# A change to a kernel

A Trainium2 kernel in raw Bass. Each change is traced through the code before it is run; then its result is given, and at the end why.

## The inputs

From the reference program:

~~~python
kernel_name = 'mk_adj_resnorm_d2_adj_r2_ce7e87'
~~~

The reference program's inputs, by name, type and shape:

~~~text
x: float32 [128, 128, 512]
adj: float32 [128, 128, 128]
L0_gnn_Wq: float32 [512, 512]
L0_gnn_Wk: float32 [512, 512]
L0_gnn_Wv: float32 [512, 512]
L0_gnn_Wo: float32 [512, 512]
L1_gnn_router_w: float32 [512, 4]
L1_gnn_router_b: float32 [4]
L1_gnn_expert_w: float32 [4, 512, 512]
L1_gnn_bn_gamma: float32 [4, 512]
L1_gnn_bn_beta: float32 [4, 512]
~~~

## The kernel

This version passes the check below. Parts that the changes do not touch are left out, as marked.

~~~python
from contextlib import ExitStack
import concourse.bass as bass
from concourse import mybir
F32 = mybir.dt.float32
F32R = mybir.dt.float32r
U32 = mybir.dt.uint32
ALU = mybir.AluOpType
ACT = mybir.ActivationFunctionType
AX_X = mybir.AxisListType.X
P = 128
HEADS = 16
EPS = 1e-5
BIG = 3.0e38
UNROLL = 4
KEPT_EVERY = UNROLL
GROUP = 2
def passes(hi_a, lo_a, hi_b, lo_b):
    return ((hi_a, hi_b), (hi_a, lo_b), (lo_a, hi_b))
def is_kept(s):
    return s % KEPT_EVERY == KEPT_EVERY - 2
def attention_phase(nc, io, W_hi, W_lo, w_stage, expert_w_in, ident, x1_dram, B, D):
    C = D // P
    HD = D // HEADS
    HC = P // HD
    SCALE = float(D) ** -0.5
    GN = GROUP * P
    UNITS = 2 * C // GROUP
    AHEAD = 12
    Q, K, V, O = range(4)
    with ExitStack() as ctx:
        def sb(name, shape, dt=F32):
            return ctx.enter_context(nc.sbuf_tensor(name, shape, dt))
        def sem(name):
            return ctx.enter_context(nc.semaphore(name))
# ... lines 35 to 48 left out
        x1 = sb("x1", [P, UNROLL, D])
# ... lines 50 to 54 left out
        stats = sb("stats", [P, 2, 6])
        mean_var = sb("mean_var", [P, 2, 2])
        var_eps = sb("var_eps", [P, 2])
        rstd = sb("rstd", [P, 2])
        minus_half = sb("minus_half", [P, 1])
        bank = [ctx.enter_context(nc.psum_tensor(f"att_bank{i}", [P, D], F32)) for i in range(8)]
        BANK_A, BANK_B, BANK_O, BANK_WO = 4, 5, 6, 7
# ... lines 62 to 77 left out
        res_done, stats_done, mv_done, ve_done = sem("res_done"), sem("stats_done"), sem("mv_done"), sem("ve_done")
# ... lines 79 to 81 left out
        LAST = B - UNROLL
        def for_steps(eng, body):
            with eng.Fori(0, LAST // UNROLL) as i:
                for s in range(UNROLL):
                    body(i * UNROLL + s, s, i, False)
            for s in range(UNROLL):
                body(LAST + s, s, LAST // UNROLL, True)
        def exists(step, last, ahead):
            return not last or step + ahead < B
        block = ctx.enter_context(nc.Block())
        @block.sync
        def _(sp):
            def load_xt(g, p):
                sp.dma_start(xt_stage[:, p], io["x_t"][g]).then_inc(xt_in[p], 16)
            def load_w(n):
                sp.dma_start(w_stage[:, n % 2], io["w"][n]).then_inc(w_in[n], 16)
            load_xt(0, 0)
            load_w(Q)
            load_w(K)
            load_xt(1, 1)
            sp.dma_start(adj_nat[:, 0], io["adj"][0]).then_inc(adj_in[0], 16)
            for n in (V, O):
                sp.wait_ge(w_lo_done, n - 1)
                load_w(n)
            for s in range(1, UNROLL):
                sp.dma_start(adj_nat[:, s], io["adj"][s]).then_inc(adj_in[s], 16)
            for s in range(UNROLL):
                sp.dma_start(x_nat[:, s], io["x"][s]).then_inc(x_in[s], 16)
            for e in range(2):
                sp.wait_ge(w_lo_done, V + e + 1)
                sp.dma_start(w_stage[:, e], io["expert_w"][e].rearrange("(c p) k -> p c k", p=P))\
                  .then_inc(expert_w_in[e], 16)
            def body(t, s, i, last):
                if s % 2 == 0 and not last:
                    g = i * 2 + s // 2
                    sp.wait_ge(xt_lo_done, g + 1)
                    load_xt(g + 2, s // 2)
                if exists(t, last, UNROLL):
                    sp.wait_ge(bias_done, t + 1)
                    sp.dma_start(adj_nat[:, s], io["adj"][t + UNROLL]).then_inc(adj_in[s], 16)
                    sp.wait_ge(res_done, t + 2)
                    sp.dma_start(x_nat[:, s], io["x"][t + UNROLL]).then_inc(x_in[s], 16)
                sp.wait_ge(x1_done, t + 1)
                sp.dma_start(x1_dram[t], x1[:, s]).then_inc(x1_out[s], 16)
            for_steps(sp, body)
            for s in range(UNROLL):
                sp.wait_ge(x1_out[s], 16 * (B // UNROLL + 1))
# ... lines 129 to 278 left out
            def body(t, s, i, last):
                for c in (1, 3):
                    act.wait_ge(pt_ps, 4 * t + c + 1)
                    nc.scalar.activation(probs_t[:, c * D:(c + 1) * D], bank[c][:, :],
                                         ACT.Copy).then_inc(pt_odd, 1)
                act.wait_ge(pv_ps, t + 1)
                nc.scalar.activation(o_hi[:, :, :], bank[BANK_O][:, :].rearrange("p (c n) -> p c n", c=C),
                                     ACT.Copy).then_inc(o_hi_done, 1)
                if exists(t, last, 2):
                    copy_v(t + 2, (s + 2) % UNROLL, BANK_WO)
                ahead = s + 3
                for k, heads in ((0, range(0, 8)), (2, range(8, 14)), (None, range(14, HEADS))):
                    if exists(t, last, 1):
                        exps(t + 1, heads)
                    if exists(t, last, 3) and k is not None:
                        copy_qk(AHEAD + 4 * t + k, k, ahead % 2, (ahead // 2) % 2)
            for_steps(act, body)
        @block.vector
        def _(dve):
# ... lines 298 to 357 left out
            def body(t, s, i, last):
# ... lines 359 to 388 left out
                if more:
                    scales(t + 1, 0)
                dve.wait_ge(stats_done, t + 1)
                if exists(t, last, 3):
                    copy_qk(AHEAD + 4 * t + 1, 1, ahead % 2, (ahead // 2) % 2)
                nc.vector.bn_aggr(mean_var[:, s % 2], stats[:, s % 2]).then_inc(mv_done, 1)
                if more:
                    inverse(t + 1, 1)
# ... lines 397 to 401 left out
                nc.vector.tensor_scalar(var_eps[:, s % 2:s % 2 + 1], mean_var[:, s % 2, 1:2], EPS, None,
                                        ALU.add).then_inc(ve_done, 1)
                if more:
                    scales(t + 1, 2)
# ... lines 406 to 410 left out
                nc.vector.tensor_scalar(x1[:, s], res[:, s % 2], mean_var[:, s % 2, 0:1],
                                        rstd[:, s % 2:s % 2 + 1], ALU.subtract,
                                        ALU.mult).then_inc(x1_done, 1)
            for_steps(dve, body)
        @block.gpsimd
        def _(pool):
            for s in range(UNROLL):
                pool.sem_inc(x1_out[s], 16)
            nc.gpsimd.memset(minus_half[:, :], -0.5).then_inc(const_done, 1)
            nc.gpsimd.memset(ident[:, :], 0.0).then_inc(const_done, 1)
            pool.wait_ge(const_done, 2)
            nc.gpsimd.affine_select(out=ident[:, :], in_=ident[:, :], compare_op=ALU.not_equal, fill=1.0,
                                    base=0, pattern=[[-1, P]], channel_multiplier=1).then_inc(const_done, 1)
            def xt_low(g, p):
                pool.wait_ge(xt_hi_done, g + 1)
                nc.gpsimd.tensor_tensor(xt_lo[:, p], xt_stage[:, p], xt_hi[:, p].bitcast(F32),
                                        ALU.subtract).then_inc(xt_lo_done, 1)
            def normalise(t, c):
                pool.wait_ge(scale_done, C * t + c + 1)
                part = probs[:, c * D:(c + 1) * D].rearrange("p (h m) -> p h m", h=HC)
                by = row_scale[:, c * HC:(c + 1) * HC].unsqueeze(2).to_broadcast([P, HC, P])
                nc.gpsimd.tensor_tensor(part, part, by, ALU.mult).then_inc(probs_done, 1)
            xt_low(0, 0)
            xt_low(1, 1)
            for c in range(C):
                normalise(0, c)
            def body(t, s, i, last):
                if s % 2 and not last:
                    xt_low(i * 2 + s // 2 + 2, s // 2)
                if exists(t, last, 1):
                    normalise(t + 1, 0)
                    normalise(t + 1, 1)
                pool.wait_ge(ve_done, t + 1)
                nc.gpsimd.tensor_tensor(rstd[:, s % 2:s % 2 + 1], var_eps[:, s % 2:s % 2 + 1],
                                        minus_half[:, :], ALU.pow).then_inc(rstd_done, 1)
                if exists(t, last, 1):
                    normalise(t + 1, 2)
                    normalise(t + 1, 3)
            for_steps(pool, body)
def expert_phase(nc, io, W_hi, W_lo, w_stage, expert_w_in, ones, expert_row, kept, out_sum, out_sq,
                 x1_dram, y_dram, B, D, E):
    C = D // P
    HALF = C // 2
    ROUNDS = 2
    with ExitStack() as ctx:
        def sb(name, shape, dt=F32):
            return ctx.enter_context(nc.sbuf_tensor(name, shape, dt))
        def sem(name):
            return ctx.enter_context(nc.semaphore(name))
# ... lines 460 to 467 left out
        x1 = sb("g_x1", [P, UNROLL, D])
# ... lines 469 to 478 left out
        ps_y = [ctx.enter_context(nc.psum_tensor(f"ps_y{i}", [P, 2, D], F32)) for i in range(2)]
        ps_scores = ctx.enter_context(nc.psum_tensor("ps_scores", [1, E], F32))
        ps_o = [ctx.enter_context(nc.psum_tensor(f"ps_o{i}", [P, D], F32)) for i in range(2)]
        router_in = sem("router_in")
        e_hi_done, e_lo_done = sem("e_hi_done"), sem("e_lo_done")
        x1_in = [sem(f"g_x1_in{i}") for i in range(UNROLL)]
# ... lines 485 to 493 left out
        out_ps, out_done, sq_done = sem("out_ps"), sem("out_done"), sem("sq_done")
        filled, sum_done, sqsum_done = sem("filled"), sem("acc_sum_done"), sem("acc_sq_done")
        def for_steps(eng, body):
            def rounds(i, last):
                for n in range(ROUNDS):
                    for s in range(UNROLL):
                        r = i * ROUNDS + n
                        body(r * UNROLL + s, s, r, last, (n, s) == (ROUNDS - 1, UNROLL - 1))
            with eng.Fori(0, B // (ROUNDS * UNROLL) - 1) as i:
                rounds(i, False)
            rounds(B // (ROUNDS * UNROLL) - 1, True)
        def exists(step, last, ahead):
            return not last or step + ahead < B
        block = ctx.enter_context(nc.Block())
        @block.sync
        def _(sp):
            def load(t, s):
                sp.dma_start(x1[:, s], x1_dram[t]).then_inc(x1_in[s], 16)
                sp.dma_start(adj_t[:, s, 0:P], io["adj_t"][t]).then_inc(adj_in[s], 16)
            load(0, 0)
            sp.dma_start(router_w[:, :, :], io["router_w"].rearrange("(c p) e -> p c e", p=P)).then_inc(router_in, 16)
            sp.dma_start(router_b[:, :], io["router_b"].unsqueeze(0)).then_inc(router_in, 16)
            load(1, 1)
            for e in range(2, E):
                sp.dma_start(staged[e], io["expert_w"][e].rearrange("(c p) k -> p c k", p=P))\
                  .then_inc(expert_w_in[e], 16)
            for s in range(2, UNROLL):
                load(s, s)
            def body(t, s, i, last, ends):
                if exists(t, last, UNROLL):
                    sp.wait_ge(y_ps, t + 1)
                    load(t + UNROLL, s)
                if not is_kept(s):
                    sp.wait_ge(out_done, t + 3)
                    sp.dma_start(y_dram[t], out[:, s]).then_inc(out_stored[s], 16)
            for_steps(sp, body)
            for s in range(UNROLL):
                if not is_kept(s):
                    sp.wait_ge(out_stored[s], 16 * (B // UNROLL + 1))
        @block.tensor
        def _(pe):
            def y_product(t, s, rnd):
                pe.wait_ge(x1_in[s], rnd * 16 + 16)
                pe.wait_ge(adj_in[s], rnd * 16 + 16)
                pe.wait_ge(y_lo_done, t + 1)
                for c in range(C):
                    dst = ps_y[s % 2][:, c // HALF, c % HALF * (P + 1):(c % HALF + 1) * (P + 1)]
                    mm = pe.matmul(dst, x1[:, s, c * P:(c + 1) * P], adj_t[:, s, :], start=True, stop=True)
                mm.then_inc(y_ps, 1)
            def router_scores(t, s):
                pe.wait_ge(part_done, t + 1)
                pe.wait_ge(expert_done, t + 1)
                pe.matmul(ps_scores[:, :], ones[:, 0:1], part_score[:, :],
                          start=True, stop=True).then_inc(scores_ps, 1)
            def load_expert(t):
                return pe.value_load(expert_row[0:1, bass.ds(t, 1)], min_val=0, max_val=E - 1)
            def out_product(t, s, e):
                p = s % 2
                pe.wait_ge(y_lo_done, t + 3)
                pe.wait_ge(out_done, t + 1)
                of_expert = [w[:, bass.ds(e, 1)].rearrange("p a c n -> p (a c) n") for w in (W_hi, W_lo)]
                todo = [(a, w, k) for a, w in passes(y_hi, y_lo, *of_expert) for k in range(C)]
                for m, (a, w, k) in enumerate(todo):
                    mm = pe.matmul(ps_o[p][:, :], a[:, s, k * P:(k + 1) * P], w[:, k, :],
                                   start=m == 0, stop=m == len(todo) - 1)
                mm.then_inc(out_ps, 1)
            pe.wait_ge(filled, 5)
            pe.wait_ge(router_in, 32)
            for s in range(2):
                y_product(s, s, 0)
                router_scores(s, s)
            pe.wait_ge(e_lo_done, E)
            loaded = []
            def body(t, s, i, last, ends):
                pe.wait_ge(expert_done, t + 2)
                if exists(t, last, 2):
                    y_product(t + 2, (s + 2) % UNROLL, i + (s + 2) // UNROLL)
                out_product(t, s, loaded.pop() if loaded else load_expert(t))
                if not ends:
                    pe.wait_ge(expert_done, t + 3)
                    loaded.append(load_expert(t + 1))
                if exists(t, last, 2):
                    router_scores(t + 2, (s + 2) % UNROLL)
            for_steps(pe, body)
        @block.scalar
        def _(act):
            def y_high(t, s):
                act.wait_ge(y_ps, t + 1)
                nc.scalar.activation(halves_of(y_hi, s), y_of(s)[0], ACT.Copy).then_inc(y_hi_done, 1)
            def cut_weights(e):
                act.wait_ge(expert_w_in[e], 16)
                nc.scalar.activation(W_hi[:, e], staged[e], ACT.Copy).then_inc(e_hi_done, 1)
            cut_weights(0)
            cut_weights(1)
            for s in range(2):
                y_high(s, s)
            for e in range(2, E):
                cut_weights(e)
            def body(t, s, i, last, ends):
                if exists(t, last, 2):
                    y_high(t + 2, (s + 2) % UNROLL)
                act.wait_ge(out_done, t + 3)
                act.wait_ge(sqsum_done, t + 1)
                nc.scalar.activation(sq[:, s % 2], out[:, s], ACT.Square).then_inc(sq_done, 1)
            for_steps(act, body)
        @block.vector
        def _(dve):
            def y_low(t, s):
# ... lines 602 to 604 left out
                nc.vector.tensor_tensor(halves_of(y_lo, s), y_of(s)[0], halves_of(y_hi, s).bitcast(F32),
                                        ALU.subtract).then_inc(y_lo_done, 1)
            def part_scores(t, s):
                dve.wait_ge(node_sum_done, t + 1)
                nc.vector.tensor_tensor(products[:, :, :],
                                        node_sum[:, s, :].unsqueeze(1).to_broadcast([P, E, C]),
                                        router_w[:, :, :].rearrange("p c e -> p e c"),
                                        ALU.mult).then_inc(products_done, 1)
                dve.wait_ge(products_done, t + 1)
                nc.vector.tensor_reduce(part_score[:, :], products[:, :, :], AX_X, ALU.add).then_inc(part_done, 1)
            def route(t):
                dve.wait_ge(scores_ps, t + 1)
                nc.vector.scalar_tensor_tensor(out=scores[:, 0:E], in0=ps_scores[:, :], scalar=1.0 / P,
                                               in1=router_b[:, :], op0=ALU.mult,
                                               op1=ALU.add).then_inc(scores_done, 1)
                dve.wait_ge(scores_done, t + 1)
                dve.sem_inc(route_go, 1)
                nc.vector.max(best[:, :], scores[:, :]).then_inc(best_done, 1)
                dve.wait_ge(best_done, t + 1)
                dve.sem_inc(route_go, 1)
# ... lines 625 to 631 left out
            def rest_of_weights(e):
                dve.wait_ge(e_hi_done, e + 1)
                nc.vector.tensor_tensor(W_lo[:, e], staged[e], W_hi[:, e].bitcast(F32),
                                        ALU.subtract).then_inc(e_lo_done, 1)
            rest_of_weights(0)
            rest_of_weights(1)
# ... lines 638 to 645 left out
            def body(t, s, i, last, ends):
                if exists(t, last, 2):
                    y_low(t + 2, (s + 2) % UNROLL)
                    part_scores(t + 2, (s + 2) % UNROLL)
                if is_kept(s - 1):
                    dve.wait_ge(out_done, t + 2)
                    nc.vector.tensor_copy(kept[:, bass.ds(i, 1), :].rearrange("p a n -> p (a n)"),
                                          out[:, s - 1]).then_inc(kept_done, 1)
                dve.wait_ge(out_ps, t + 1)
                if is_kept(s):
                    dve.wait_ge(kept_done, i + 1)
                else:
                    dve.wait_ge(out_stored[s], i * 16 + 16)
                dve.wait_ge(sum_done, t + 1)
                nc.vector.tensor_copy(out[:, s], ps_o[s % 2][:, :]).then_inc(out_done, 1)
                if exists(t, last, 2):
                    route(t + 2)
            for_steps(dve, body)
        @block.gpsimd
        def _(pool):
            nc.gpsimd.memset(scores[:, :], -BIG).then_inc(filled, 1)
            nc.gpsimd.memset(ones[:, :], 1.0).then_inc(filled, 1)
            nc.gpsimd.memset(adj_t[:, :, P:P + 1], 1.0).then_inc(filled, 1)
            for s in range(UNROLL):
                pool.sem_inc(out_stored[s], 16)
            pool.sem_inc(sum_done, UNROLL)
            pool.sem_inc(sqsum_done, 2)
            nc.gpsimd.memset(out_sum[:, :, :], 0.0).then_inc(filled, 1)
            nc.gpsimd.memset(out_sq[:, :, :], 0.0).then_inc(filled, 1)
            pool.wait_ge(filled, 5)
            def body(t, s, i, last, ends):
                pool.wait_ge(expert_done, t + 2)
                e = pool.value_load(expert_row[0:1, bass.ds(t, 1)], min_val=0, max_val=E - 1)
                pool.wait_ge(out_done, t + 3)
                pool.wait_ge(sum_done, t + UNROLL)
                acc = out_sum[:, bass.ds(e, 1), :].rearrange("p a n -> p (a n)")
                nc.gpsimd.tensor_tensor(acc, acc, out[:, s], ALU.add).then_inc(sum_done, 1)
                pool.wait_ge(sq_done, t + 1)
                pool.wait_ge(sqsum_done, t + 2)
                acc = out_sq[:, bass.ds(e, 1), :].rearrange("p a n -> p (a n)")
                nc.gpsimd.tensor_tensor(acc, acc, sq[:, s % 2], ALU.add).then_inc(sqsum_done, 1)
            for_steps(pool, body)
def norm_phase(nc, io, ident, ones, expert_row, kept, out_sum, out_sq, x1_dram, y_dram, out_dram, B, D, E):
    C = D // P
    N = E * C
    RING = 8
    QUADS = RING // UNROLL
    SUMS = 4
    LOW = slice(32, 64)
    with ExitStack() as ctx:
        def sb(name, shape, dt=F32):
            return ctx.enter_context(nc.sbuf_tensor(name, shape, dt))
        def sem(name):
            return ctx.enter_context(nc.semaphore(name))
        gamma, beta = sb("gamma", [P, N]), sb("beta", [P, N])
        expert_f, is_expert = sb("expert_f", [1, B]), sb("is_expert", [1, E, B])
        graphs = sb("graphs", [1, E])
        rows_of, inv_count = sb("rows_of", [P, E]), sb("inv_count", [P, E])
        mean, msq, mean2 = sb("bn_mean", [P, N]), sb("bn_msq", [P, N]), sb("bn_mean2", [P, N])
        var_eps, inv = sb("bn_var_eps", [P, N]), sb("bn_inv", [P, N])
        half_n, half_u = sb("half_n", [P, N]), sb("half_u", [P, UNROLL])
        mul_col, m_mul, add_col = sb("mul_col", [P, N]), sb("m_mul", [P, N]), sb("add_col", [P, N])
        diag = sb("diag", [P, 2, N, P])
        mul_row, add_row = sb("mul_row", [P, E, D]), sb("add_row", [P, E, D], F32R)
        pick = sb("pick", [P, P], F32R)
        y = sb("n_y", [P, RING, D])
        x1 = sb("n_x1", [P, RING, D])
        z = sb("n_z", [P, RING, D])
        outs = sb("n_out", [P, RING, D])
        stats = sb("n_stats", [P, UNROLL, 6])
        m_diff, m_sum, v_sum = sb("m_diff", [P, UNROLL]), sb("m_sum", [P, UNROLL]), sb("v_sum", [P, UNROLL])
        m_diff2, v_eps = sb("m_diff2", [P, UNROLL]), sb("v_eps", [P, UNROLL])
        ve, nm = sb("n_ve", [P, 2, UNROLL]), sb("n_nm", [P, 2, UNROLL])
        rstd, nb = sb("n_rstd", [P, 2, UNROLL]), sb("n_nb", [P, 2, UNROLL])
        ps_cols = ctx.enter_context(nc.psum_tensor("ps_cols", [P, 2, N], F32))
        ps_count = ctx.enter_context(nc.psum_tensor("ps_count", [P, E], F32))
        ps_z = [ctx.enter_context(nc.psum_tensor(f"ps_z{i}", [P, D], F32)) for i in range(SUMS)]
        ps_rows = [ctx.enter_context(nc.psum_tensor(f"ps_rows{i}", [P, D], F32)) for i in range(2)]
        gb_in, cols_ps, step, inv_done = sem("gb_in"), sem("cols_ps"), sem("bn_step"), sem("bn_inv_done")
        eq_done, count_ps = sem("eq_done"), sem("count_ps")
        halves, diag_done, rows_ps, rows_done = sem("halves"), sem("diag_done"), sem("rows_ps"), sem("rows_done")
        y_in = [sem(f"n_y_in{i}") for i in range(RING)]
        x1_in = [sem(f"n_x1_in{i}") for i in range(RING)]
        stored = [sem(f"stored{i}") for i in range(RING)]
        scaled_done, sum_ps, z_done = sem("scaled_done"), sem("n_sum_ps"), sem("z_done")
        add_hi_done, picks = sem("add_hi_done"), sem("picks")
        stats_done, mv_done, ve_done = sem("n_stats_done"), sem("n_mv_done"), sem("n_ve_done")
        rstd_done, nb_done, out_done = sem("n_rstd_done"), sem("nb_done"), sem("n_out_done")
        ROUNDS = B // RING
        def for_steps(eng, body):
            with eng.Fori(0, ROUNDS - 1) as i:
                for s in range(RING):
                    body(i * RING + s, s, i, False)
            for s in range(RING):
                body((ROUNDS - 1) * RING + s, s, ROUNDS - 1, True)
        block = ctx.enter_context(nc.Block())
        @block.sync
        def _(sp):
            sp.dma_start(gamma[:, :], io["gamma"]).then_inc(gb_in, 16)
            sp.dma_start(beta[:, :], io["beta"]).then_inc(gb_in, 16)
            def load(t, s):
                if not is_kept(s):
                    sp.dma_start(y[:, s], y_dram[t]).then_inc(y_in[s], 16)
                sp.dma_start(x1[:, s], x1_dram[t]).then_inc(x1_in[s], 16)
            for s in range(RING):
                load(s, s)
            def body(t, s, i, last):
                if not last:
                    sp.wait_ge(z_done, t + 1 + RING)
                    load(t + RING, s)
            for_steps(sp, body)
        @block.tensor
        def _(pe):
            for w, acc in enumerate((out_sum, out_sq)):
                for e in range(E):
                    for c in range(C):
                        mm = pe.matmul(ps_cols[:, w, e * C + c:e * C + c + 1], acc[:, e, c * P:(c + 1) * P],
                                       ones[:, 0:1], start=True, stop=True)
            mm.then_inc(cols_ps, 1)
            pe.wait_ge(step, 3)
            pe.matmul(ps_count[:, :], ones[0:1, :], graphs[:, :], start=True, stop=True).then_inc(count_ps, 1)
            for w in range(2):
                pe.wait_ge(diag_done, w + 1)
                for e in range(E):
                    n = w * E + e
                    if n >= 2:
                        pe.wait_ge(rows_done, n - 1)
                    for c in range(C):
                        mm = pe.matmul(ps_rows[n % 2][:, c * P:(c + 1) * P], ones[:, :],
                                       diag[:, w, e * C + c, :], start=True, stop=True)
                    mm.then_inc(rows_ps, 1)
            pe.wait_ge(picks, 3)
            pe.wait_ge(rows_done, 2 * E)
            def body(t, s, i, last):
                e = pe.value_load(expert_row[0:1, bass.ds(t, 1)], min_val=0, max_val=E - 1)
                pe.wait_ge(scaled_done, t + 1)
                pe.wait_ge(z_done, t + RING - SUMS + 1)
                dst = ps_z[s % SUMS][:, :]
                pe.matmul(dst, ident[:, :], y[:, s], start=True, stop=False)
                pe.matmul(dst, pick[:, :], add_row[:, bass.ds(e, 1), :].rearrange("p a n -> p (a n)"),
                          start=False, stop=True).then_inc(sum_ps, 1)
            for_steps(pe, body)
        @block.vector
        def _(dve):
            count = [0]
            def chain(instruction):
                count[0] += 1
                instruction.then_inc(step, 1)
                dve.wait_ge(step, count[0])
            by_expert = "p (e c) -> p e c"
            over = inv_count[:, :].unsqueeze(2).to_broadcast([P, E, C])
            chain(nc.vector.tensor_copy(expert_f[:, :], expert_row[:, :]))
            for e in range(E):
                ins = nc.vector.tensor_scalar(is_expert[:, e, :], expert_f[:, :], float(e), None, ALU.is_equal)
                if e < E - 1:
                    ins.then_inc(eq_done, 1)
            dve.wait_ge(eq_done, E - 1)
            chain(ins)
            chain(nc.vector.tensor_reduce(graphs[:, :], is_expert[:, :, :], AX_X, ALU.add))
            dve.wait_ge(count_ps, 1)
            chain(nc.vector.tensor_scalar(rows_of[:, :], ps_count[:, :], float(P), 1.0, ALU.mult, ALU.max))
            chain(nc.vector.reciprocal(inv_count[:, :], rows_of[:, :]))
            dve.wait_ge(cols_ps, 1)
            chain(nc.vector.tensor_tensor(mean[:, :].rearrange(by_expert, e=E),
                                          ps_cols[:, 0, :].rearrange(by_expert, e=E), over, ALU.mult))
            chain(nc.vector.tensor_tensor(msq[:, :].rearrange(by_expert, e=E),
                                          ps_cols[:, 1, :].rearrange(by_expert, e=E), over, ALU.mult))
            chain(nc.vector.tensor_tensor(mean2[:, :], mean[:, :], mean[:, :], ALU.mult))
            chain(nc.vector.scalar_tensor_tensor(out=var_eps[:, :], in0=msq[:, :], scalar=EPS, in1=mean2[:, :],
                                                 op0=ALU.add, op1=ALU.subtract))
            dve.wait_ge(gb_in, 32)
            dve.wait_ge(inv_done, 1)
            chain(nc.vector.tensor_tensor(mul_col[:, :], inv[:, :], gamma[:, :], ALU.mult))
            chain(nc.vector.tensor_tensor(m_mul[:, :], mean[:, :], mul_col[:, :], ALU.mult))
            chain(nc.vector.tensor_tensor(add_col[:, :], beta[:, :], m_mul[:, :], ALU.subtract))
            for w, col in enumerate((mul_col, add_col)):
                nc.vector.tensor_tensor(diag[:, w], ident[:, :].unsqueeze(1).to_broadcast([P, N, P]),
                                        col[:, :].unsqueeze(2).to_broadcast([P, N, P]),
                                        ALU.mult).then_inc(diag_done, 1)
            for e in range(E):
                dve.wait_ge(rows_ps, e + 1)
                nc.vector.tensor_copy(mul_row[:, e, :], ps_rows[e % 2][:, :]).then_inc(rows_done, 1)
            for e in range(E):
                dve.wait_ge(add_hi_done, e + 1)
                nc.vector.tensor_tensor(add_row[LOW, e, :], ps_rows[e % 2][LOW, :],
                                        add_row[LOW, e, :].bitcast(F32), ALU.subtract).then_inc(rows_done, 1)
            def body(t, s, i, last):
                if s % 2 == 0:
                    return
                pair = ((t - 1, s - 1), (t, s))
                for n, place in pair:
                    dve.wait_ge(sum_ps, n + 1)
                    dve.wait_ge(x1_in[place], i * 16 + 16)
                    dve.wait_ge(out_done, n + 1)
                    nc.vector.scalar_tensor_tensor(out=z[:, place], in0=ps_z[place % SUMS][:, :], scalar=0.0,
                                                   in1=x1[:, place], op0=ALU.max,
                                                   op1=ALU.add).then_inc(z_done, 1)
                for n, place in pair:
                    dve.wait_ge(z_done, n + 1 + RING)
                    nc.vector.bn_stats(stats[:, place % UNROLL], z[:, place]).then_inc(stats_done, 1)
                if s % UNROLL == UNROLL - 1:
                    u = s // UNROLL
                    r = i * QUADS + u
                    dve.wait_ge(stats_done, t + 1)
                    nc.vector.tensor_tensor(m_diff[:, :], stats[:, :, 1], stats[:, :, 4],
                                            ALU.subtract).then_inc(mv_done, 1)
                    nc.vector.tensor_tensor(m_sum[:, :], stats[:, :, 1], stats[:, :, 4],
                                            ALU.add).then_inc(mv_done, 1)
                    nc.vector.tensor_tensor(v_sum[:, :], stats[:, :, 2], stats[:, :, 5],
                                            ALU.add).then_inc(mv_done, 1)
                    dve.wait_ge(mv_done, r * 5 + 3)
                    nc.vector.scalar_tensor_tensor(out=m_diff2[:, :], in0=m_diff[:, :], scalar=0.25,
                                                   in1=m_diff[:, :], op0=ALU.mult,
                                                   op1=ALU.mult).then_inc(mv_done, 1)
                    nc.vector.tensor_scalar(v_eps[:, :], v_sum[:, :], 1.0 / D, EPS, ALU.mult,
                                            ALU.add).then_inc(mv_done, 1)
                    nc.vector.tensor_scalar(nm[:, u, :], m_sum[:, :], -0.5, None, ALU.mult).then_inc(ve_done, 1)
                    dve.wait_ge(mv_done, r * 5 + 5)
                    nc.vector.tensor_tensor(ve[:, u, :], v_eps[:, :], m_diff2[:, :], ALU.add).then_inc(ve_done, 1)
            for_steps(dve, body)
        @block.gpsimd
        def _(pool):
            pool.sem_inc(out_done, RING)
            pool.sem_inc(z_done, RING)
            for s in range(RING):
                pool.sem_inc(stored[s], 16)
            nc.gpsimd.memset(half_n[:, :], -0.5).then_inc(halves, 1)
            nc.gpsimd.memset(half_u[:, :], -0.5).then_inc(halves, 1)
            nc.gpsimd.memset(pick[:, :].bitcast(F32), 0.0).then_inc(picks, 1)
            pool.wait_ge(picks, 1)
            for row in (0, LOW.start):
                nc.gpsimd.memset(pick[row:row + 1, :].bitcast(F32), 1.0).then_inc(picks, 1)
            pool.wait_ge(picks, 3)
            pool.wait_ge(halves, 2)
            pool.wait_ge(step, 9)
            nc.gpsimd.tensor_tensor(inv[:, :], var_eps[:, :], half_n[:, :], ALU.pow).then_inc(inv_done, 1)
            pool.wait_ge(rows_done, E)
            def scale(t, s, i):
                e = pool.value_load(expert_row[0:1, bass.ds(t, 1)], min_val=0, max_val=E - 1)
                if is_kept(s):
                    pool.wait_ge(z_done, t + 1)
                    src = kept[:, bass.ds(i * QUADS + s // UNROLL, 1), :].rearrange("p a n -> p (a n)")
                else:
                    pool.wait_ge(y_in[s], i * 16 + 16)
                    src = y[:, s]
                nc.gpsimd.tensor_tensor(y[:, s], src,
                                        mul_row[:, bass.ds(e, 1), :].rearrange("p a n -> p (a n)"),
                                        ALU.mult).then_inc(scaled_done, 1)
            for s in range(UNROLL):
                scale(s, s, 0)
            def body(t, s, i, last):
                if not last or s + UNROLL < RING:
                    scale(t + UNROLL, (s + UNROLL) % RING, i + (s + UNROLL) // RING)
                if s % UNROLL == UNROLL - 1:
                    u = s // UNROLL
                    r = i * QUADS + u
                    pool.wait_ge(ve_done, r * 2 + 2)
                    nc.gpsimd.tensor_tensor(rstd[:, u, :], ve[:, u, :], half_u[:, :], ALU.pow).then_inc(rstd_done, 1)
                    pool.wait_ge(rstd_done, r + 1)
                    nc.gpsimd.tensor_tensor(nb[:, u, :], nm[:, u, :], rstd[:, u, :], ALU.mult).then_inc(nb_done, 1)
            for_steps(pool, body)
        @block.scalar
        def _(act):
            for e in range(E):
                act.wait_ge(rows_ps, E + e + 1)
                nc.scalar.activation(add_row[:, e, :], ps_rows[e % 2][:, :], ACT.Copy).then_inc(add_hi_done, 1)
            def body(t, s, i, last):
                u, k = s // UNROLL, s % UNROLL
                act.wait_ge(nb_done, i * QUADS + u + 1)
                act.wait_ge(stored[s], i * 16 + 16)
                nc.scalar.activation(outs[:, s], z[:, s], ACT.Identity, bias=nb[:, u, k:k + 1],
                                     scale=rstd[:, u, k:k + 1]).then_inc(out_done, 1)
                act.wait_ge(out_done, t + RING + 1)
                act.dma_start(out_dram[t], outs[:, s]).then_inc(stored[s], 16)
            for_steps(act, body)
            for s in range(RING):
                act.wait_ge(stored[s], 16 * (B // RING + 1))
def build(nc, io, out_dram, B, D, E):
    C = D // P
    x1_dram = nc.dram_tensor("x1_scratch", [B, P, D], F32, kind="Internal").ap()
    y_dram = nc.dram_tensor("y_scratch", [B, P, D], F32, kind="Internal").ap()
    with ExitStack() as ctx:
        def sb(name, shape, dt=F32):
            return ctx.enter_context(nc.sbuf_tensor(name, shape, dt))
        w_stage = sb("w_stage", [P, 2, C, D])
        expert_w_in = [ctx.enter_context(nc.semaphore(f"expert_w_in{e}")) for e in range(E)]
        ident = sb("ident", [P, P])
        ones = sb("ones", [P, P])
        expert_row = sb("expert_row", [1, B], U32)
        def cut_weights(phase, inner):
            hi = inner.enter_context(nc.sbuf_tensor(f"{phase}_hi", [P, 4, C, D], F32R))
            lo = inner.enter_context(nc.sbuf_tensor(f"{phase}_lo", [P, 4, C, D], F32R))
            return hi, lo
        with ExitStack() as inner:
            W_hi, W_lo = cut_weights("att_w", inner)
            attention_phase(nc, io, W_hi, W_lo, w_stage, expert_w_in, ident, x1_dram, B, D)
        kept = sb("kept", [P, B // KEPT_EVERY, D])
        out_sum, out_sq = sb("out_sum", [P, E, D]), sb("out_sq", [P, E, D])
        with ExitStack() as inner:
            W_hi, W_lo = cut_weights("exp_w", inner)
            expert_phase(nc, io, W_hi, W_lo, w_stage, expert_w_in, ones, expert_row, kept, out_sum, out_sq,
                         x1_dram, y_dram, B, D, E)
        norm_phase(nc, io, ident, ones, expert_row, kept, out_sum, out_sq, x1_dram, y_dram, out_dram, B, D, E)
def kernel(x, adj, L0_gnn_Wq, L0_gnn_Wk, L0_gnn_Wv, L0_gnn_Wo, L1_gnn_router_w, L1_gnn_router_b,
# ... lines 950 to 954 left out
    B, n, D = x.shape
    E = L1_gnn_expert_w.shape[0]
    C = D // P
    def features_first(w):
        return np.asarray(w).T.reshape(C, P, D).transpose(1, 0, 2)
# ... lines 960 to 973 left out
    for name, a in arrays.items():
        a = np.ascontiguousarray(a)
        maps[f"in_{name}"] = a
        io[name] = nc.dram_tensor(f"in_{name}", a.shape, mybir.dt.from_np(a.dtype), kind="ExternalInput").ap()
    out = nc.dram_tensor("out_x", [B, n, D], F32, kind="ExternalOutput").ap()
# ... lines 979 to 982 left out
~~~

## The check

Each version is built for the chip and then run in the instruction-level simulator with its race detector on. The run must end, and the outputs must be finite and agree with the reference within bounds. A version can fail by a data race, a semaphore race, a deadlock, NaN or inf, wrong values, a read of memory that it has not written, or a refusal by the build. The simulator fills memory that was never written with NaN and refuses most reads of bytes that still belong to an earlier tile.

## Change 1, to the kernel above

~~~diff
--- before.py
+++ after.py
@@ -688,10 +688,11 @@
 def norm_phase(nc, io, ident, ones, expert_row, kept, out_sum, out_sq, x1_dram, y_dram, out_dram, B, D, E):
     C = D // P
     N = E * C
-    RING = 8
+    RING = 16
     QUADS = RING // UNROLL
     SUMS = 4
     LOW = slice(32, 64)
+    HIGH_LOW = LOW.stop
     with ExitStack() as ctx:
         def sb(name, shape, dt=F32):
             return ctx.enter_context(nc.sbuf_tensor(name, shape, dt))
@@ -704,31 +705,40 @@
         mean, msq, mean2 = sb("bn_mean", [P, N]), sb("bn_msq", [P, N]), sb("bn_mean2", [P, N])
         var_eps, inv = sb("bn_var_eps", [P, N]), sb("bn_inv", [P, N])
         half_n, half_u = sb("half_n", [P, N]), sb("half_u", [P, UNROLL])
-        mul_col, m_mul, add_col = sb("mul_col", [P, N]), sb("m_mul", [P, N]), sb("add_col", [P, N])
-        diag = sb("diag", [P, 2, N, P])
+        m_mul = sb("m_mul", [P, N])
+        cols = sb("bn_cols", [P, 2, 2, N])
+        col_t = sb("bn_col_t", [HIGH_LOW, P], F32R)
+        sums_sb = sb("bn_sums", [2 * E, D])
+        sum_into = sb("sum_into", [P, 2 * E, 2 * E])
+        mul_from = sb("mul_from", [HIGH_LOW, N, P], F32R)
+        add_from = sb("add_from", [HIGH_LOW, N, 2, LOW.start], F32R)
         mul_row, add_row = sb("mul_row", [P, E, D]), sb("add_row", [P, E, D], F32R)
         pick = sb("pick", [P, P], F32R)
         y = sb("n_y", [P, RING, D])
         x1 = sb("n_x1", [P, RING, D])
-        z = sb("n_z", [P, RING, D])
-        outs = sb("n_out", [P, RING, D])
         stats = sb("n_stats", [P, UNROLL, 6])
         m_diff, m_sum, v_sum = sb("m_diff", [P, UNROLL]), sb("m_sum", [P, UNROLL]), sb("v_sum", [P, UNROLL])
         m_diff2, v_eps = sb("m_diff2", [P, UNROLL]), sb("v_eps", [P, UNROLL])
-        ve, nm = sb("n_ve", [P, 2, UNROLL]), sb("n_nm", [P, 2, UNROLL])
-        rstd, nb = sb("n_rstd", [P, 2, UNROLL]), sb("n_nb", [P, 2, UNROLL])
-        ps_cols = ctx.enter_context(nc.psum_tensor("ps_cols", [P, 2, N], F32))
-        ps_count = ctx.enter_context(nc.psum_tensor("ps_count", [P, E], F32))
+        ve, nm = sb("n_ve", [P, QUADS, UNROLL]), sb("n_nm", [P, QUADS, UNROLL])
+        rstd, nb = sb("n_rstd", [P, QUADS, UNROLL]), sb("n_nb", [P, QUADS, UNROLL])
+        ps_sums = ctx.enter_context(nc.psum_tensor("ps_sums", [2 * E, D], F32))
+        ps_cols = ctx.enter_context(nc.psum_tensor("ps_cols", [P, C, 2 * E], F32))
         ps_z = [ctx.enter_context(nc.psum_tensor(f"ps_z{i}", [P, D], F32)) for i in range(SUMS)]
         ps_rows = [ctx.enter_context(nc.psum_tensor(f"ps_rows{i}", [P, D], F32)) for i in range(2)]
+        row_banks = ps_rows + ps_z
+        ps_count, ps_col_t = ps_rows[0][:, 0:E], ps_rows[1][0:HIGH_LOW, 0:P]
         gb_in, cols_ps, step, inv_done = sem("gb_in"), sem("cols_ps"), sem("bn_step"), sem("bn_inv_done")
         eq_done, count_ps = sem("eq_done"), sem("count_ps")
-        halves, diag_done, rows_ps, rows_done = sem("halves"), sem("diag_done"), sem("rows_ps"), sem("rows_done")
-        y_in = [sem(f"n_y_in{i}") for i in range(RING)]
-        x1_in = [sem(f"n_x1_in{i}") for i in range(RING)]
+        sums_ps, sums_done = sem("sums_ps"), sem("sums_done")
+        mul_from_done, add_from_done = sem("mul_from_done"), sem("add_from_done")
+        halves, cols_done, col_t_ps = sem("halves"), sem("cols_done"), sem("col_t_ps")
+        col_hi_done, col_lo_done = sem("col_hi_done"), sem("col_lo_done")
+        rows_ps, mul_done, add_done = sem("rows_ps"), sem("mul_done"), sem("add_done")
+        into_zero, into_done = sem("into_zero"), sem("into_done")
+        tiles_in = [sem(f"n_tiles_in{i}") for i in range(RING)]
         stored = [sem(f"stored{i}") for i in range(RING)]
         scaled_done, sum_ps, z_done = sem("scaled_done"), sem("n_sum_ps"), sem("z_done")
-        add_hi_done, picks = sem("add_hi_done"), sem("picks")
+        picks = sem("picks")
         stats_done, mv_done, ve_done = sem("n_stats_done"), sem("n_mv_done"), sem("n_ve_done")
         rstd_done, nb_done, out_done = sem("n_rstd_done"), sem("nb_done"), sem("n_out_done")
         ROUNDS = B // RING
@@ -743,39 +753,60 @@
         def _(sp):
             sp.dma_start(gamma[:, :], io["gamma"]).then_inc(gb_in, 16)
             sp.dma_start(beta[:, :], io["beta"]).then_inc(gb_in, 16)
-            def load(t, s):
+            def load_y(t, s):
+                sp.dma_start(y[:, s], y_dram[t]).then_inc(tiles_in[s], 16)
+            def load_x1(t, s):
+                sp.dma_start(x1[:, s], x1_dram[t]).then_inc(tiles_in[s], 16)
+            for s in range(RING):
                 if not is_kept(s):
-                    sp.dma_start(y[:, s], y_dram[t]).then_inc(y_in[s], 16)
-                sp.dma_start(x1[:, s], x1_dram[t]).then_inc(x1_in[s], 16)
-            for s in range(RING):
-                load(s, s)
+                    load_y(s, s)
+                load_x1(s, s)
             def body(t, s, i, last):
                 if not last:
-                    sp.wait_ge(z_done, t + 1 + RING)
-                    load(t + RING, s)
+                    if not is_kept(s):
+                        sp.wait_ge(sum_ps, t + 1)
+                        load_y(t + RING, s)
+                    sp.wait_ge(stored[s], i * 16 + 16)
+                    load_x1(t + RING, s)
             for_steps(sp, body)
         @block.tensor
         def _(pe):
+            pe.wait_ge(into_done, 2 * E)
             for w, acc in enumerate((out_sum, out_sq)):
                 for e in range(E):
-                    for c in range(C):
-                        mm = pe.matmul(ps_cols[:, w, e * C + c:e * C + c + 1], acc[:, e, c * P:(c + 1) * P],
-                                       ones[:, 0:1], start=True, stop=True)
+                    n = w * E + e
+                    mm = pe.matmul(ps_sums[:, :], sum_into[:, n, :], acc[:, e, :], start=n == 0, stop=n == 2 * E - 1)
+            mm.then_inc(sums_ps, 1)
+            pe.wait_ge(step, 3)
+            pe.matmul(ps_count, ones[0:1, :], graphs[:, :], start=True, stop=True).then_inc(count_ps, 1)
+            pe.wait_ge(sums_done, 1)
+            for c in range(C):
+                mm = pe.transpose(ps_cols[:, c, :], sums_sb[:, c * P:(c + 1) * P], ident[0:2 * E, 0:2 * E])
             mm.then_inc(cols_ps, 1)
-            pe.wait_ge(step, 3)
-            pe.matmul(ps_count[:, :], ones[0:1, :], graphs[:, :], start=True, stop=True).then_inc(count_ps, 1)
-            for w in range(2):
-                pe.wait_ge(diag_done, w + 1)
-                for e in range(E):
-                    n = w * E + e
-                    if n >= 2:
-                        pe.wait_ge(rows_done, n - 1)
-                    for c in range(C):
-                        mm = pe.matmul(ps_rows[n % 2][:, c * P:(c + 1) * P], ones[:, :],
-                                       diag[:, w, e * C + c, :], start=True, stop=True)
-                    mm.then_inc(rows_ps, 1)
+            pe.wait_ge(cols_done, 1)
+            pe.transpose(ps_col_t, cols[:, :, :, :].rearrange("p a w n -> p (a w n)"),
+                         ident[:, :]).then_inc(col_t_ps, 1)
+            pe.wait_ge(mul_from_done, 1)
+            pe.wait_ge(add_from_done, 2)
+            pe.wait_ge(col_hi_done, 1)
+            pe.wait_ge(col_lo_done, 1)
+            for e in range(E):
+                if e == E - 1:
+                    pe.wait_ge(mul_done, 1)
+                for c in range(C):
+                    mm = pe.matmul(row_banks[2 * e % 6][:, c * P:(c + 1) * P], mul_from[:, e * C + c, :],
+                                   col_t[:, :], start=True, stop=True)
+                mm.then_inc(rows_ps, 1)
+                if e == E - 1:
+                    pe.wait_ge(add_done, 1)
+                for c in range(C):
+                    mm = pe.matmul(row_banks[(2 * e + 1) % 6][0:HIGH_LOW, c * P:(c + 1) * P],
+                                   add_from[:, e * C + c, :, :].rearrange("k h m -> k (h m)"),
+                                   col_t[:, :], start=True, stop=True)
+                mm.then_inc(rows_ps, 1)
             pe.wait_ge(picks, 3)
-            pe.wait_ge(rows_done, 2 * E)
+            pe.wait_ge(mul_done, E)
+            pe.wait_ge(add_done, E)
             def body(t, s, i, last):
                 e = pe.value_load(expert_row[0:1, bass.ds(t, 1)], min_val=0, max_val=E - 1)
                 pe.wait_ge(scaled_done, t + 1)
@@ -802,47 +833,49 @@
             dve.wait_ge(eq_done, E - 1)
             chain(ins)
             chain(nc.vector.tensor_reduce(graphs[:, :], is_expert[:, :, :], AX_X, ALU.add))
+            of_mul = [ident[0:HIGH_LOW, at:at + N].unsqueeze(2).to_broadcast([HIGH_LOW, N, P]) for at in (0, LOW.start)]
+            nc.vector.tensor_tensor(mul_from[:, :, :], of_mul[0], of_mul[1], ALU.add).then_inc(mul_from_done, 1)
+            for h, at in enumerate((N, LOW.start + N)):
+                nc.vector.tensor_copy(add_from[:, :, h, :], ident[0:HIGH_LOW, at:at + N].unsqueeze(2)
+                                      .to_broadcast([HIGH_LOW, N, LOW.start])).then_inc(add_from_done, 1)
             dve.wait_ge(count_ps, 1)
-            chain(nc.vector.tensor_scalar(rows_of[:, :], ps_count[:, :], float(P), 1.0, ALU.mult, ALU.max))
+            chain(nc.vector.tensor_scalar(rows_of[:, :], ps_count, float(P), 1.0, ALU.mult, ALU.max))
             chain(nc.vector.reciprocal(inv_count[:, :], rows_of[:, :]))
             dve.wait_ge(cols_ps, 1)
             chain(nc.vector.tensor_tensor(mean[:, :].rearrange(by_expert, e=E),
-                                          ps_cols[:, 0, :].rearrange(by_expert, e=E), over, ALU.mult))
+                                          ps_cols[:, :, 0:E].rearrange("p c e -> p e c"), over, ALU.mult))
             chain(nc.vector.tensor_tensor(msq[:, :].rearrange(by_expert, e=E),
-                                          ps_cols[:, 1, :].rearrange(by_expert, e=E), over, ALU.mult))
+                                          ps_cols[:, :, E:2 * E].rearrange("p c e -> p e c"), over, ALU.mult))
             chain(nc.vector.tensor_tensor(mean2[:, :], mean[:, :], mean[:, :], ALU.mult))
             chain(nc.vector.scalar_tensor_tensor(out=var_eps[:, :], in0=msq[:, :], scalar=EPS, in1=mean2[:, :],
                                                  op0=ALU.add, op1=ALU.subtract))
             dve.wait_ge(gb_in, 32)
             dve.wait_ge(inv_done, 1)
-            chain(nc.vector.tensor_tensor(mul_col[:, :], inv[:, :], gamma[:, :], ALU.mult))
-            chain(nc.vector.tensor_tensor(m_mul[:, :], mean[:, :], mul_col[:, :], ALU.mult))
-            chain(nc.vector.tensor_tensor(add_col[:, :], beta[:, :], m_mul[:, :], ALU.subtract))
-            for w, col in enumerate((mul_col, add_col)):
-                nc.vector.tensor_tensor(diag[:, w], ident[:, :].unsqueeze(1).to_broadcast([P, N, P]),
-                                        col[:, :].unsqueeze(2).to_broadcast([P, N, P]),
-                                        ALU.mult).then_inc(diag_done, 1)
+            def twice(tile):
+                return tile.unsqueeze(1).to_broadcast([P, 2, N])
+            chain(nc.vector.tensor_tensor(cols[:, :, 0, :], twice(inv[:, :]), twice(gamma[:, :]), ALU.mult))
+            chain(nc.vector.tensor_tensor(m_mul[:, :], mean[:, :], cols[:, 0, 0, :], ALU.mult))
+            nc.vector.tensor_tensor(cols[:, :, 1, :], twice(beta[:, :]), twice(m_mul[:, :]),
+                                    ALU.subtract).then_inc(cols_done, 1)
+            dve.wait_ge(col_hi_done, 1)
+            nc.vector.tensor_tensor(col_t[LOW, :], ps_col_t[LOW, :], col_t[LOW, :].bitcast(F32),
+                                    ALU.subtract).then_inc(col_lo_done, 1)
             for e in range(E):
-                dve.wait_ge(rows_ps, e + 1)
-                nc.vector.tensor_copy(mul_row[:, e, :], ps_rows[e % 2][:, :]).then_inc(rows_done, 1)
-            for e in range(E):
-                dve.wait_ge(add_hi_done, e + 1)
-                nc.vector.tensor_tensor(add_row[LOW, e, :], ps_rows[e % 2][LOW, :],
-                                        add_row[LOW, e, :].bitcast(F32), ALU.subtract).then_inc(rows_done, 1)
+                dve.wait_ge(rows_ps, 2 * e + 1)
+                nc.vector.tensor_copy(mul_row[:, e, :], row_banks[2 * e % 6][:, :]).then_inc(mul_done, 1)
             def body(t, s, i, last):
                 if s % 2 == 0:
                     return
                 pair = ((t - 1, s - 1), (t, s))
                 for n, place in pair:
                     dve.wait_ge(sum_ps, n + 1)
-                    dve.wait_ge(x1_in[place], i * 16 + 16)
-                    dve.wait_ge(out_done, n + 1)
-                    nc.vector.scalar_tensor_tensor(out=z[:, place], in0=ps_z[place % SUMS][:, :], scalar=0.0,
+                    dve.wait_ge(tiles_in[place], (i + 1) * (16 if is_kept(place) else 32))
+                    nc.vector.scalar_tensor_tensor(out=x1[:, place], in0=ps_z[place % SUMS][:, :], scalar=0.0,
                                                    in1=x1[:, place], op0=ALU.max,
                                                    op1=ALU.add).then_inc(z_done, 1)
                 for n, place in pair:
                     dve.wait_ge(z_done, n + 1 + RING)
-                    nc.vector.bn_stats(stats[:, place % UNROLL], z[:, place]).then_inc(stats_done, 1)
+                    nc.vector.bn_stats(stats[:, place % UNROLL], x1[:, place]).then_inc(stats_done, 1)
                 if s % UNROLL == UNROLL - 1:
                     u = s // UNROLL
                     r = i * QUADS + u
@@ -865,10 +898,12 @@
             for_steps(dve, body)
         @block.gpsimd
         def _(pool):
-            pool.sem_inc(out_done, RING)
             pool.sem_inc(z_done, RING)
-            for s in range(RING):
-                pool.sem_inc(stored[s], 16)
+            nc.gpsimd.memset(sum_into[:, :, :], 0.0).then_inc(into_zero, 1)
+            pool.wait_ge(into_zero, 1)
+            for n in range(2 * E):
+                nc.gpsimd.memset(sum_into[:, n, n:n + 1], 1.0).then_inc(into_done, 1)
+            pool.wait_ge(into_done, 2 * E)
             nc.gpsimd.memset(half_n[:, :], -0.5).then_inc(halves, 1)
             nc.gpsimd.memset(half_u[:, :], -0.5).then_inc(halves, 1)
             nc.gpsimd.memset(pick[:, :].bitcast(F32), 0.0).then_inc(picks, 1)
@@ -879,14 +914,14 @@
             pool.wait_ge(halves, 2)
             pool.wait_ge(step, 9)
             nc.gpsimd.tensor_tensor(inv[:, :], var_eps[:, :], half_n[:, :], ALU.pow).then_inc(inv_done, 1)
-            pool.wait_ge(rows_done, E)
+            pool.wait_ge(mul_done, E)
             def scale(t, s, i):
                 e = pool.value_load(expert_row[0:1, bass.ds(t, 1)], min_val=0, max_val=E - 1)
                 if is_kept(s):
                     pool.wait_ge(z_done, t + 1)
                     src = kept[:, bass.ds(i * QUADS + s // UNROLL, 1), :].rearrange("p a n -> p (a n)")
                 else:
-                    pool.wait_ge(y_in[s], i * 16 + 16)
+                    pool.wait_ge(tiles_in[s], i * 32 + 32)
                     src = y[:, s]
                 nc.gpsimd.tensor_tensor(y[:, s], src,
                                         mul_row[:, bass.ds(e, 1), :].rearrange("p a n -> p (a n)"),
@@ -906,20 +941,24 @@
             for_steps(pool, body)
         @block.scalar
         def _(act):
+            act.wait_ge(sums_ps, 1)
+            nc.scalar.activation(sums_sb[:, :], ps_sums[:, :], ACT.Copy).then_inc(sums_done, 1)
+            act.wait_ge(col_t_ps, 1)
+            nc.scalar.activation(col_t[:, :], ps_col_t, ACT.Copy).then_inc(col_hi_done, 1)
             for e in range(E):
-                act.wait_ge(rows_ps, E + e + 1)
-                nc.scalar.activation(add_row[:, e, :], ps_rows[e % 2][:, :], ACT.Copy).then_inc(add_hi_done, 1)
+                act.wait_ge(rows_ps, 2 * e + 2)
+                nc.scalar.activation(add_row[0:HIGH_LOW, e, :], row_banks[(2 * e + 1) % 6][0:HIGH_LOW, :],
+                                     ACT.Copy).then_inc(add_done, 1)
             def body(t, s, i, last):
                 u, k = s // UNROLL, s % UNROLL
                 act.wait_ge(nb_done, i * QUADS + u + 1)
-                act.wait_ge(stored[s], i * 16 + 16)
-                nc.scalar.activation(outs[:, s], z[:, s], ACT.Identity, bias=nb[:, u, k:k + 1],
+                nc.scalar.activation(x1[:, s], x1[:, s], ACT.Identity, bias=nb[:, u, k:k + 1],
                                      scale=rstd[:, u, k:k + 1]).then_inc(out_done, 1)
-                act.wait_ge(out_done, t + RING + 1)
-                act.dma_start(out_dram[t], outs[:, s]).then_inc(stored[s], 16)
+                act.wait_ge(out_done, t + 1)
+                act.dma_start(out_dram[t], x1[:, s]).then_inc(stored[s], 16)
             for_steps(act, body)
             for s in range(RING):
-                act.wait_ge(stored[s], 16 * (B // RING + 1))
+                act.wait_ge(stored[s], 16 * (B // RING))
 def build(nc, io, out_dram, B, D, E):
     C = D // P
     x1_dram = nc.dram_tensor("x1_scratch", [B, P, D], F32, kind="Internal").ap()
~~~

### Trace

1. The hunks in the diff's order.
 - Constants: `RING` goes from 8 to 16, so `QUADS` is 4. `HIGH_LOW` is `LOW.stop`, which is 64.
 - Buffers: `mul_col`, `add_col`, `diag`, `z` and `outs` go. `cols`, `col_t`, `sums_sb`, `sum_into`, `mul_from` and `add_from` come. `ve`, `nm`, `rstd` and `nb` become `QUADS` deep. PSUM gains `ps_sums`, and `ps_cols` changes shape. `ps_count` and `ps_col_t` become views of `ps_rows`. Many semaphores change, and `tiles_in` replaces `y_in` and `x1_in`.
 - sync: loads are split, y behind `sum_ps` and x1 behind `stored`.
 - tensor: new column sums, transposes and row expansion over six banks.
 - vector: selectors, `cols`, `col_t` low half, `mul_row`; the loop works in place on `x1`.
 - gpsimd: `sum_into` is filled, the `out_done` and `stored` credits go, and waits are renamed.
 - scalar: `sums_sb`, `col_t`, `add_row[0:HIGH_LOW]`, in-place output.

2. Sizes. `cols` flattens to 4N columns, and `ps_col_t` has 64 partitions, so N is 16. W_hi has four experts, so E = 4, C = 4 and D = 512. PSUM: `ps_sums` 512 fp32 (one bank), `ps_cols` 32 fp32 (one bank), four `ps_z`, two `ps_rows`: 8 banks in all. In SBUF, `y` and `x1` at 16 x 2 KiB replace four buffers at 8 x 2 KiB, 64 KiB both ways. `diag` (16 KiB) is replaced by `mul_from` (8 KiB), `add_from` (4 KiB) and about 3 KiB of small tiles, so space does not grow.

3. Start of the phase. Does PE read `sum_into` before it is filled? It waits `into_done` for 8, and the ones follow `into_zero`. Eight matmuls accumulate rows 0 to 7 of `ps_sums`, `start` only at n = 0. `sums_done` guards the transposes of `sums_sb[:, c*128:...]` by `ident[0:8, 0:8]` into [128, 8]. The step chain counts expert_f 1, ins 2, graphs 3, rows_of 4, inv_count 5, mean 6, msq 7, mean2 8, var_eps 9. PE's `step, 3` and Pool's `step, 9` still name the right instructions. The waits run DVE graphs to PE count to DVE, with ACT in the side branch, so no cycle appears.

4. Transposed columns. `cols` row order after transpose is a*32 + w*16 + n: rows 0-15 mul, 16-31 add, 32-47 mul again, 48-63 add again. ACT writes all 64 rows of `col_t`; DVE then rewrites rows 32-63 as `ps_col_t - col_t` after `col_hi_done`. `mul_from` takes ident columns 0-15 plus 32-47, so it sums high and low. `add_from` with `at` 16 and 48 puts the high add in output rows 0-31 and the low add in rows 32-63. The products are [128, 128] and [64, 128] pieces. The values fit `pick`, which has ones at rows 0 and 32.

5. Banks of the expansion. e = 0 uses 0 and 1, e = 1 uses 2 and 3, e = 2 uses 4 and 5, e = 3 uses 0 and 1 again. Can e = 0 overwrite `ps_count` or `ps_col_t` early? `cols_done` follows the rows_of step, and `col_hi_done` with `col_lo_done` covers both readers of `ps_col_t`. At e = 3 the waits `mul_done, 1` and `add_done, 1` cover the first readers. The loop's use of `ps_z` comes after `mul_done, E` and `add_done, E`.

6. Who writes `add_row`? The scalar line is now `add_row[0:HIGH_LOW, e, :]`, partitions 0-63, for e = 0..3. The removed vector line `add_row[LOW, e, :]` wrote a part of that range. The removed scalar line wrote `add_row[:, e, :]`, all 128 partitions. No memset of `add_row` is in the diff or in the printed Pool code.

7. Who reads it? The tensor hunk ends at `pe.wait_ge(scaled_done, t + 1)` and the next hunk begins in the vector block, so the lines between are unchanged: `pe.matmul(dst, pick[:, :], add_row[:, bass.ds(e, 1), :]...`. This takes 128 contraction rows. Partitions 64-127 of `add_row` have had no write under that name at t = 0, or at any later t.

8. Does the zero in `pick` make the read harmless? `pick` is zeroed on all partitions and set only at rows 0 and 32, so finite bytes would add 0. The operand is still read: the matmul streams `rhs` through every row, as the Trainium skill's TensorE page describes. If the bytes were never written they hold NaN, and the check fails a read of memory that the kernel has not written. If they lie where the released `exp_w` tensors stood, which is plausible since those are released before the phase allocates, they hold another tensor's data, and the check refuses such a read. No schedule avoids it; the exact old contents depend on allocator placement, which is not printed.

9. The ring of 16, in brief. Slot 0: t = 0 loads y and x1 for 32 on `tiles_in[0]`; Pool's `scale` waits 32, PE sums, DVE writes `x1` in place, ACT writes it in place after `nb_done, 1` and stores after `out_done, 1`. sync waits `sum_ps, 1` for y and `stored[0] >= 16` for x1 before t = 16. Could two loads on one semaphore meet a partial wait? All waits are for full totals, (i+1)*32, and the y load follows a sum that needed the previous total, so no early meeting.

10. Deadlock in the ring? Pool's body at t = 12 calls scale(16), needing `stored[0]`, hence nb of quad 0, which Pool issued at t = 3. At t = 15 it has needed stored 0-3 only. DVE's z for t = 16 needs the same. PE waits `z_done >= t + 13` with 16 given, which is z of t - 4. The kept slot s = 2 at t = 18 waits `z_done, 19`, z of t = 2. The last round stops at `s + UNROLL < RING`. The cycle stays open.

11. Removed waits. DVE's `out_done, n + 1` guarded `z`; now the reload of `x1` follows `stored`, and z follows `tiles_in`. Reuse of `rstd[:, u]` a round later passes through z, `tiles_in` and `stored`, so ACT's reads are done. The final wait `16 * (B // RING)` matches the removed credit of 16. Nothing else fails here.

12. Weighing. The one fault is the matmul over `add_row` partitions 64-127, which the narrowed ACT write leaves unwritten. It is met at the first loop step on every schedule. The expected form is a read of bytes not written, or still another tensor's; NaN is the second form. The remaining doubt is whether finite leftovers multiplied by zero go unnoticed. Forecast: refusal of that read.

Verdict before the run: it reads memory that it has not written, or goes out of bounds (chance of passing: 24 in 100).

### Result

The version read memory that it had not written, or went out of bounds.

~~~text
RuntimeError: Attempt to read data for sbuf tensor add_row (id: 78) accessed memory that's potentially conflicting with
  - exp_w_hi (line 975, 
~~~

## Trying a fix

Steps 6 to 8 found this fault. The message names `add_row` as the tensor read and `exp_w_hi` as the conflicting one; its text is cut there. Partitions 64-127 are unwritten. The product must contract over `0:HIGH_LOW` in both operands, which needs no extra write.

~~~diff
--- before.py
+++ after.py
@@ -814,5 +814,6 @@
                 dst = ps_z[s % SUMS][:, :]
                 pe.matmul(dst, ident[:, :], y[:, s], start=True, stop=False)
-                pe.matmul(dst, pick[:, :], add_row[:, bass.ds(e, 1), :].rearrange("p a n -> p (a n)"),
+                pe.matmul(dst, pick[0:HIGH_LOW, :],
+                          add_row[0:HIGH_LOW, bass.ds(e, 1), :].rearrange("p a n -> p (a n)"),
                           start=False, stop=True).then_inc(sum_ps, 1)
             for_steps(pe, body)
~~~

The product now reads only the 64 partitions that ACT writes, guarded by `add_done, E`. Both ones of `pick`, rows 0 and 32, stay inside, and the output still has 128 partitions. No count or space changes. The small risks are a build rule on a 64-row product accumulating after a 128-row one, and a later fault in the ring of 16 that this read hid; the traced counts hold, so passing is likely. Chance of passing: 88 in 100.

The patched version passed the check.

The run confirms that contracting over `0:HIGH_LOW` removes the refused read and that the 64-row product may accumulate after the 128-row one; the patched version was not run on a chip. This cures the fault: the product no longer takes the unwritten rows. It adds no wait and gives up no overlap and no part of the change. Declaring `pick` and `add_row` with `HIGH_LOW` partitions would be another place to mend.

## Why change 1 failed

The rule that decides the case is the check's own: a plain matmul may not read bytes that still belong to an earlier tile, whatever factor they are multiplied by. Before the change, the scalar block's `add_row[:, e, :]` write filled every partition that the product reads, and the wait on `rows_done` for `2 * E` put the product after it.

On a chip `pick` is zero in rows 64-127, so finite leftovers would add nothing, while an Inf or NaN pattern would spoil the sum. `exp_w_hi` holds expert weights, finite in a passing run, but whether it underlies all those bytes is not printed; harm is unclear, and not run.

The trace in hindsight. The forecast was right, and by the right cause. Steps 6 to 8 decided it. The result settles step 8's open doubt on form: the read was refused as one of another tensor's bytes, and no NaN was reported. Step 9's "(i+1)*32" applies to slots that load y; kept slots wait for (i+1)*16. The patched version passed with the ring of 16 as changed, which agrees with steps 9 to 11.

To carry over. When a change narrows the partitions that an instruction writes, check that every later reader of the tile narrows too, a matmul's contraction rows included, or that another instruction writes the remaining partitions first; zeros in the other operand do not make unwritten rows a legal read.
